# A change to a kernel

A Trainium2 kernel in Tile for eight cores. Each change is traced through the code before it is run; then its result is given, and at the end why.

## The inputs

From the reference program:

~~~python
kernel_name = 'mk_adaln_d1_jaxref_r8_2bd802'
~~~

The reference program's inputs, by name, type and shape, before any split over the cores:

~~~text
L0_attn_x: bfloat16 [8, 512, 128]
L0_attn_Wqkv: bfloat16 [384, 128]
L0_attn_bqkv: bfloat16 [384]
L0_attn_Wout: bfloat16 [128, 128]
L0_attn_bout: bfloat16 [128]
L0_attn_gamma: bfloat16 [128]
L0_attn_beta: bfloat16 [128]
L0_ffn_ln1_w: bfloat16 [128]
L0_ffn_ln1_b: bfloat16 [128]
L0_ffn_w_qkv: bfloat16 [128, 384]
L0_ffn_w_proj: bfloat16 [128, 128]
L0_ffn_ln2_w: bfloat16 [128]
L0_ffn_ln2_b: bfloat16 [128]
L0_ffn_gate_w: bfloat16 [128, 8]
L0_ffn_gate_b: bfloat16 [8]
L0_ffn_w1: bfloat16 [8, 128, 512]
L0_ffn_w2: bfloat16 [8, 512, 128]
L0_c: bfloat16 [8, 128]
L0_wmod: bfloat16 [128, 768]
~~~

## The kernel

This version passes the check below.

~~~python
import numpy as np
import concourse.bass as bass
import concourse.tile as tile
from concourse import mybir
F32 = mybir.dt.float32
BF = mybir.dt.bfloat16
FH = mybir.dt.float16
U32 = mybir.dt.uint32
A = mybir.AluOpType
AF = mybir.ActivationFunctionType
PSUM = bass.MemoryType.PSUM
P = 128
NT = 4
H = 16
HE = 8
NE = 8
ROWS_A = ["bq", "bk", "bv", "bout", "gamma", "beta"]
ROWS_B = ["ln2w", "ln2b", "gate_b"]
RI = {n: i for rows in (ROWS_A, ROWS_B) for i, n in enumerate(rows)}
NR = len(ROWS_A)
SHIFT = 72.0
def input_shard_spec():
    ax = ("core_a", "core_b", "hbm")
    return {"L0_attn_x": (ax, None, None), "L0_c": (ax, None)}
def _consts():
    ident = np.eye(P, dtype=np.float32)
    causal = np.triu(np.ones((64, 64), np.float32))
    causal = np.concatenate([causal, causal], axis=0)
    m16 = (np.arange(P)[:, None] // HE == np.arange(H)[None, :]).astype(np.float32)
    hm = np.repeat(m16.reshape(P, 4, 4).sum(1), P, axis=1)
    bd = np.repeat(m16, HE + 1, axis=1)
    code = np.concatenate([ident * (e + 1) - 1 for e in range(NE)], axis=1)
    iota8 = np.tile(np.arange(NE, dtype=np.float32), (P, 1))
    sel = np.zeros((NR, NR, P), np.float32)
    for r in range(NR):
        sel[r, r] = 1
    f = lambda *t: np.concatenate(t, axis=1).astype(np.float16)
    return f(ident), f(sel.reshape(NR, -1)), f(causal, hm, bd), f(iota8, code)
def kernel(tc, ins, outs):
    nc = tc.nc
    out = outs[0]
    I = {k[3:]: v for k, v in ins.items()}
    x, c = I["attn_x"], I["c"]
    tabs = [nc.inline_tensor(t, name=n) for t, n in zip(_consts(), ("t_id", "t_sel", "t_mask", "t_code"))]
    from contextlib import ExitStack
    with ExitStack() as st:
        cp = st.enter_context(tc.tile_pool(name="cp", bufs=1))
        wk = st.enter_context(tc.tile_pool(name="wk", bufs=3))
        sp = st.enter_context(tc.tile_pool(name="sp", bufs=2, space=PSUM))
        ap = st.enter_context(tc.tile_pool(name="ap", bufs=2, space=PSUM))
        mp = st.enter_context(tc.tile_pool(name="mp", bufs=2, space=PSUM))
        def load(shape, dt, name, src, eng=nc.sync):
            t = cp.tile(shape, dt, name=name)
            eng.dma_start(out=t[:], in_=src)
            return t
        def row(v, r=1):
            return v[:].rearrange("(r d) -> r d", r=r)
        def col(v):
            return v.rearrange("(p o) -> p o", o=1)
        veca = cp.tile([len(ROWS_A), P], BF, name="veca")
        vecb = cp.tile([len(ROWS_B), P], BF, name="vecb")
        nc.gpsimd.memset(vecb[:], 0.0)
        xt = load([P, NT, P], BF, "xt", x[0].rearrange("(t p) d -> p t d", p=P))
        ident_t = load([P, P], FH, "ident", tabs[0][:], nc.scalar)
        ccol = load([P, 1], BF, "ccol", col(c[0]), nc.scalar)
        wq_n = load([P, 3, P], BF, "wq_n", I["attn_Wqkv"].rearrange("(j p) d -> p j d", p=P))
        wmod = load([P, 6 * P], BF, "wmod", I["wmod"][:], nc.scalar)
        nc.sync.dma_start(out=veca[0:3, :], in_=row(I["attn_bqkv"], 3))
        sel_t = load([NR, NR * P], FH, "sel_t", tabs[1][:], nc.scalar)
        nc.sync.dma_start(out=veca[3:4, :], in_=row(I["attn_bout"]))
        nc.sync.dma_start(out=veca[4:5, :], in_=row(I["attn_gamma"]))
        nc.sync.dma_start(out=veca[5:6, :], in_=row(I["attn_beta"]))
        masks = load([P, P * 4 + 64 + 144], FH, "masks", tabs[2][:])
        wo_n = load([P, P], BF, "wo_n", I["attn_Wout"][:])
        lncol = cp.tile([P, 2], BF, name="lncol")
        nc.sync.dma_start(out=lncol[:, 0:1], in_=col(I["ffn_ln1_w"]))
        nc.sync.dma_start(out=lncol[:, 1:2], in_=col(I["ffn_ln1_b"]))
        w2qkv = load([P, 3 * P], BF, "w2qkv", I["ffn_w_qkv"][:])
        wproj = load([P, P], BF, "wproj", I["ffn_w_proj"][:])
        nc.sync.dma_start(out=vecb[0:1, :], in_=row(I["ffn_ln2_w"]))
        nc.sync.dma_start(out=vecb[1:2, :], in_=row(I["ffn_ln2_b"]))
        nc.sync.dma_start(out=vecb[2:3, 0:NE], in_=row(I["ffn_gate_b"]))
        gw = load([P, NE], BF, "gw", I["ffn_gate_w"][:])
        codes = load([P, NE + NE * P], FH, "codes", tabs[3][:])
        w1 = load([P, NE, 512], BF, "w1", I["ffn_w1"].rearrange("e d h -> d e h"))
        w2 = cp.tile([P, 4, NE, P], BF, name="w2")
        for cc in range(4):
            nc.sync.dma_start(out=w2[:, cc], in_=I["ffn_w2"][:, cc * P:(cc + 1) * P, :].rearrange("e p d -> p e d"))
        ident = ident_t[:]
        def sel(r, n=P):
            k = len(ROWS_A) if r in ROWS_A else len(ROWS_B)
            return sel_t[0:k, RI[r] * P:RI[r] * P + n]
        causal = masks[:, 0:64]
        hmd = masks[:, 64:64 + 512].rearrange("p (j t) -> p j t", j=4)
        bd = masks[:, 576:576 + 144]
        iota8 = codes[:, 0:NE]
        code = codes[:, NE:NE + NE * P]
        identb = cp.tile([P, P], BF, name="identb")
        nc.vector.tensor_copy(out=identb[:], in_=ident)
        nhalf = cp.tile([P, 4], F32, name="nhalf")
        nc.gpsimd.memset(nhalf[:], -0.5)
        def mtile(shape, dt=F32):
            return mp.tile(shape, dt, name="m")
        th = cp.tile([P, 1], F32, name="th")
        nc.scalar.activation(th[:], ccol[:], AF.Tanh, scale=0.5)
        sc = cp.tile([P, 1], FH, name="sc")
        nc.vector.scalar_tensor_tensor(out=sc[:], in0=th[:], scalar=1.0, in1=ccol[:], op0=A.add, op1=A.mult)
        wT_p = mtile([P, 3, P], BF)
        for j in range(3):
            nc.tensor.transpose(wT_p[:, j, :], wq_n[:, j, :], identb[:])
        wT = cp.tile([P, 3, P], BF, name="wT")
        nc.scalar.copy(wT[:], wT_p[:])
        modT = mtile([P, 2])
        for j in range(2):
            nc.tensor.matmul(modT[:, j:j + 1], wmod[:, j * P:(j + 1) * P], sc[:], start=(j == 0), stop=(j == 1))
        mods = cp.tile([P, 2], F32, name="mods")
        nc.vector.tensor_scalar(out=mods[:, 0:1], in0=modT[:, 0:1], scalar1=0.5, scalar2=None, op0=A.mult)
        nc.vector.tensor_scalar(out=mods[:, 1:2], in0=modT[:, 1:2], scalar1=0.5, scalar2=1.0, op0=A.mult, op1=A.add)
        scb = cp.tile([P, P], FH, name="scb")
        nc.gpsimd.tensor_copy(out=scb[:], in_=sc[:, 0:1].to_broadcast([P, P]))
        woT = cp.tile([P, P], BF, name="woT")
        mb = cp.tile([P, 4, P], F32, name="mb")
        gg = cp.tile([P, 2, P], F32, name="gg")
        sg = cp.tile([P, 2, P], F32, name="sg")
        gam = cp.tile([P, P], F32, name="gam")
        gbe = cp.tile([P, P], F32, name="gbe")
        cb1 = cp.tile([P, P], F32, name="cb1")
        xb = cp.tile([P, NT, P], F32, name="xb")
        vb = cp.tile([P, 2, P], F32, name="vb")
        def setup2():
            wo_p = mtile([P, P], BF)
            nc.tensor.transpose(wo_p[:], wo_n[:], identb[:])
            nc.scalar.copy(woT[:], wo_p[:])
            mb_p = mtile([P, 4, P])
            nc.tensor.matmul(mb_p[:], scb[:], wmod[:, 2 * P:6 * P], start=True, stop=True)
            nc.scalar.activation(mb[:], mb_p[:], AF.Copy, scale=0.5)
            gsrc = mb[:, 0:4:3, :]
            nc.gpsimd.tensor_scalar(out=sg[:], in0=gsrc, scalar1=0.0, scalar2=2.0, op0=A.is_ge, op1=A.mult)
            nc.gpsimd.tensor_scalar(out=sg[:], in0=sg[:], scalar1=-1.0, scalar2=1.0, op0=A.add, op1=A.mult)
            nc.gpsimd.tensor_tensor(out=gg[:], in0=sg[:], in1=gsrc, op=A.mult)
            nc.gpsimd.tensor_scalar(out=gg[:], in0=gg[:], scalar1=0.25, scalar2=None, op0=A.max)
            nc.gpsimd.tensor_tensor(out=gg[:], in0=sg[:], in1=gg[:], op=A.mult)
            va = wk.tile([P, 2, P], F32, name="va")
            va_p = mtile([P, 2, P])
            for k, r in enumerate(("gamma", "beta")):
                nc.tensor.matmul(va_p[:, k, :], sel(r), veca[:], start=(k == 0), stop=(k == 1))
            nc.scalar.copy(va[:], va_p[:])
            nc.gpsimd.tensor_tensor(out=gam[:], in0=gg[:, 0, :], in1=va[:, 0, :], op=A.mult)
            nc.gpsimd.tensor_tensor(out=gbe[:], in0=gg[:, 0, :], in1=va[:, 1, :], op=A.mult)
            for i in range(NT):
                nc.gpsimd.tensor_tensor(out=xb[:, i, :], in0=xt[:, i, :], in1=gbe[:], op=A.add)
            nc.gpsimd.tensor_scalar(out=cb1[:], in0=mb[:, 2, :], scalar1=1.0, scalar2=1.0, op0=A.add, op1=A.mult)
        def setup3():
            vb_p = mtile([P, 2, P])
            for k, r in enumerate(("ln2w", "ln2b")):
                nc.tensor.matmul(vb_p[:, k, :], sel(r), vecb[:], start=(k == 0), stop=(k == 1))
            nc.scalar.copy(vb[:], vb_p[:])
        def ln_stats(src, eps=1e-5):
            s6 = wk.tile([P, 6], F32, name="s6")
            nc.vector.bn_stats(out=s6[:], in_=src)
            mv = wk.tile([P, 2], F32, name="mv")
            nc.vector.bn_aggr(out=mv[:], in_=s6[:])
            ve = wk.tile([P, 1], F32, name="ve")
            nc.gpsimd.tensor_scalar(out=ve[:], in0=mv[:, 1:2], scalar1=eps, scalar2=None, op0=A.add)
            rs = wk.tile([P, 1], F32, name="rs")
            nc.gpsimd.tensor_tensor(out=rs[:], in0=ve[:], in1=nhalf[:, 0:1], op=A.pow)
            return mv[:, 0:1], rs[:]
        hT = cp.tile([P, NT, P], FH, name="hT")
        qk = cp.tile([P, NT, 2, P], FH, name="qk")
        vones = cp.tile([P, NT, H, 9], FH, name="vones")
        nc.gpsimd.memset(vones[:, :, :, 8:9], 1.0)
        v2 = cp.tile([P, NT, H, 9], FH, name="v2")
        nc.gpsimd.memset(v2[:, :, :, 8:9], 1.0)
        ktok = cp.tile([P, NT, P], FH, name="ktok")
        x1 = cp.tile([P, NT, P], F32, name="x1")
        h2 = cp.tile([P, NT, P], F32, name="h2")
        h2h = cp.tile([P, NT, P], FH, name="h2h")
        q2 = cp.tile([P, NT, P], FH, name="q2")
        k2m = cp.tile([P, NT, 4, P], FH, name="k2m")
        kr = cp.tile([P, 4], F32, name="kr")
        pt = cp.tile([P, NT, NT, H, P], BF, name="pt")
        fin = cp.tile([P, NT, P], BF, name="fin")
        def stage_a(i, mid=None):
            mu, rs = ln_stats(xt[:, i, :])
            xh = wk.tile([P, P], FH, name="xh")
            nc.vector.tensor_scalar(out=xh[:], in0=xt[:, i, :], scalar1=mu, scalar2=rs, op0=A.subtract, op1=A.mult)
            xT = mtile([P, P], FH)
            nc.tensor.transpose(xT[:], xh[:], ident)
            nc.vector.tensor_scalar(out=hT[:, i, :], in0=xT[:], scalar1=mods[:, 1:2], scalar2=mods[:, 0:1], op0=A.mult, op1=A.add)
            if mid:
                mid()
            qkp = mtile([P, 3, P])
            for j, r in enumerate(("bq", "bk")):
                nc.tensor.matmul(qkp[:, j, :], wT[:, j, :], hT[:, i, :], start=(j == 0), stop=False)
                nc.tensor.matmul(qkp[:, j, :], veca[:], sel(r), start=False, stop=False)
            nc.tensor.matmul(qkp[:, 2, :], hT[:, i, :], wT[:, 2, :], start=False, stop=False)
            nc.tensor.matmul(qkp[:, 2, :], sel("bv"), veca[:], start=False, stop=True)
            ee = wk.tile([P, 2, P], F32, name="ee")
            nc.scalar.activation(ee[:], qkp[:, 0:2, :], AF.Exp)
            rr = wk.tile([P, 2, P], F32, name="rr")
            nc.vector.tensor_scalar(out=rr[:], in0=qkp[:, 0:2, :], scalar1=0.0, scalar2=1e-4, op0=A.max, op1=A.add)
            nc.vector.scalar_tensor_tensor(out=qk[:, i], in0=ee[:], scalar=1.0, in1=rr[:], op0=A.min, op1=A.add)
            nc.scalar.copy(vones[:, i, :, 0:8], qkp[:, 2, :].rearrange("p (h f) -> p h f", h=H))
            km = wk.tile([P, 4, P], FH, name="km")
            nc.vector.tensor_tensor(out=km[:], in0=qk[:, i, 1, None, :].to_broadcast([P, 4, P]), in1=hmd, op=A.mult)
            kT = mtile([P, P], FH)
            nc.tensor.transpose(kT[:], qk[:, i, 1, :], ident)
            nc.scalar.copy(ktok[:, i, :], kT[:])
            am = wk.tile([P, 4, 4, 64], BF, name="am", bufs=2)
            for half in range(2):
                sps = sp.tile([P, 2, 8, 64], F32, name="s")
                for s in range(2):
                    for j in range(4):
                        for g2 in range(2):
                            g = 2 * half + g2
                            nc.tensor.matmul(sps[64 * s:64 * s + 64, g2, j, :], km[32 * g:32 * g + 32, j, 64 * s:64 * s + 64],
                                             qk[32 * g:32 * g + 32, i, 0, 64 * s:64 * s + 64], start=True, stop=True)
                nc.vector.tensor_tensor(out=am[:, 2 * half:2 * half + 2], in0=sps[:, :, 0:4, :],
                                        in1=causal[:, None, None, :].to_broadcast([P, 2, 4, 64]), op=A.mult)
            av = ap.tile([P, H, 9], F32, name="acc")
            ss = [1] if i == 0 else [0, 1]
            kv = mtile([P, 2, 144])
            for s in ss:
                for t in range(i):
                    nc.tensor.matmul(kv[:, s, :], ktok[:, t, :], vones[:, t].rearrange("p h f -> p (h f)"), start=(s == ss[0] and t == 0), stop=False)
                if s == 1:
                    nc.tensor.matmul(kv[:, 1, :], ktok[0:64, i, :], vones[0:64, i].rearrange("p h f -> p (h f)"), start=(i == 0), stop=True)
            kvs = wk.tile([P, 2, 144], BF, name="kvs")
            nc.vector.tensor_tensor(out=kvs[:, ss[0]:2, :], in0=kv[:, ss[0]:2, :], in1=bd[:, None, :].to_broadcast([P, len(ss), 144]), op=A.mult)
            for s in range(2):
                r = slice(64 * s, 64 * s + 64)
                if s in ss:
                    nc.tensor.matmul(av[r].rearrange("p h f -> p (h f)"), qk[:, i, 0, r], kvs[:, s, :], start=True, stop=False)
                for h in range(H):
                    nc.tensor.matmul(av[r, h, :], am[r, h // 4, h % 4, :], vones[r, i, h, :], start=(s not in ss and h == 0), stop=(h == H - 1))
            den = wk.tile([P, H], F32, name="den")
            nc.vector.tensor_scalar(out=den[:], in0=av[:, :, 8], scalar1=1e-4 * 8 ** 0.5, scalar2=None, op0=A.add)
            nc.vector.reciprocal(out=den[:], in_=den[:])
            ao = wk.tile([P, H, HE], FH, name="ao")
            nc.vector.tensor_tensor(out=ao[:], in0=av[:, :, 0:8], in1=den[:, :, None].to_broadcast([P, H, HE]), op=A.mult)
            aT_p = mtile([P, P], FH)
            nc.tensor.transpose(aT_p[:], ao[:].rearrange("p h f -> p (h f)"), ident)
            aT = wk.tile([P, P], FH, name="aT")
            nc.vector.tensor_copy(out=aT[:], in_=aT_p[:])
            op = mtile([P, P])
            nc.tensor.matmul(op[:], aT[:], woT[:], start=True, stop=False)
            nc.tensor.matmul(op[:], sel("bout"), veca[:], start=False, stop=True)
            mu, rs = ln_stats(op[:])
            t1 = wk.tile([P, P], F32, name="t1")
            nc.vector.scalar_tensor_tensor(out=t1[:], in0=op[:], scalar=mu, in1=gam[:], op0=A.subtract, op1=A.mult)
            nc.vector.scalar_tensor_tensor(out=x1[:, i, :], in0=t1[:], scalar=rs, in1=xb[:, i, :], op0=A.mult, op1=A.add)
            mu, rs = ln_stats(x1[:, i, :])
            t2 = wk.tile([P, P], F32, name="t2")
            nc.vector.scalar_tensor_tensor(out=t2[:], in0=x1[:, i, :], scalar=mu, in1=cb1[:], op0=A.subtract, op1=A.mult)
            nc.vector.scalar_tensor_tensor(out=h2[:, i, :], in0=t2[:], scalar=rs, in1=mb[:, 1, :], op0=A.mult, op1=A.add)
            nc.gpsimd.tensor_copy(out=h2h[:, i, :], in_=h2[:, i, :])
            mu, rs = ln_stats(h2[:, i, :])
            hh = wk.tile([P, P], FH, name="hh")
            nc.vector.tensor_scalar(out=hh[:], in0=h2[:, i, :], scalar1=mu, scalar2=rs, op0=A.subtract, op1=A.mult)
            hhT = mtile([P, P], FH)
            nc.tensor.transpose(hhT[:], hh[:], ident)
            xnT = wk.tile([P, P], FH, name="xnT")
            nc.vector.tensor_scalar(out=xnT[:], in0=hhT[:], scalar1=lncol[:, 0:1], scalar2=lncol[:, 1:2], op0=A.mult, op1=A.add)
            qp = mtile([P, 3, P])
            nc.tensor.matmul(qp[:, 0, :], w2qkv[:, 0:P], xnT[:], start=True, stop=False)
            nc.tensor.matmul(qp[:, 1, :], w2qkv[:, P:2 * P], xnT[:], start=False, stop=False)
            nc.tensor.matmul(qp[:, 2, :], xnT[:], w2qkv[:, 2 * P:3 * P], start=False, stop=True)
            if i == 0:
                ksum = wk.tile([P, 1], F32, name="ksum")
                nc.vector.tensor_reduce(out=ksum[:], in_=qp[:, 1, :], axis=mybir.AxisListType.X, op=A.add)
                nc.vector.tensor_scalar(out=kr[:, 0:1], in0=ksum[:], scalar1=1.0 / P, scalar2=None, op0=A.mult)
            kc = wk.tile([P, P], FH, name="kc")
            nc.vector.tensor_scalar(out=kc[:], in0=qp[:, 1, :], scalar1=kr[:, 0:1], scalar2=None, op0=A.subtract)
            nc.vector.tensor_tensor(out=k2m[:, i], in0=kc[:, None, :].to_broadcast([P, 4, P]), in1=hmd, op=A.mult)
            nc.vector.tensor_copy(out=q2[:, i, :], in_=qp[:, 0, :])
            nc.vector.tensor_copy(out=v2[:, i, :, 0:8], in_=qp[:, 2, :].rearrange("p (h f) -> p h f", h=H))
        def block(kt, qt):
            for half in range(2):
                sps = sp.tile([P, 2, 4, P], F32, name="s")
                for j in range(4):
                    for g2 in range(2):
                        g = half * 2 + g2
                        nc.tensor.matmul(sps[:, g2, j, :], k2m[32 * g:32 * g + 32, kt, j, :], q2[32 * g:32 * g + 32, qt, :], start=True, stop=True)
                nc.scalar.activation(pt[:, qt, kt, 8 * half:8 * half + 8, :], sps[:].rearrange("p a b q -> p (a b) q"), AF.Exp, bias=-SHIFT, scale=8 ** -0.5)
        def stage_b(i, cc):
            acc = ap.tile([P, H, 9], F32, name="acc")
            for kt in range(NT):
                for h in range(H):
                    nc.tensor.matmul(acc[:, h, :], pt[:, i, kt, h, :], v2[:, kt, h, :], start=(kt == 0 and h == 0), stop=(kt == NT - 1 and h == H - 1))
            den = wk.tile([P, H], F32, name="den")
            nc.vector.reciprocal(out=den[:], in_=acc[:, :, 8])
            ao = wk.tile([P, H, HE], FH, name="ao")
            nc.vector.tensor_tensor(out=ao[:], in0=acc[:, :, 0:8], in1=den[:, :, None].to_broadcast([P, H, HE]), op=A.mult)
            aT_p = mtile([P, P], FH)
            nc.tensor.transpose(aT_p[:], ao[:].rearrange("p h f -> p (h f)"), ident)
            aT = wk.tile([P, P], FH, name="aT")
            nc.vector.tensor_copy(out=aT[:], in_=aT_p[:])
            h3 = ap.tile([P, P], F32, name="acc")
            nc.tensor.matmul(h3[:], aT[:], wproj[:], start=True, stop=False)
            nc.tensor.matmul(h3[:], ident, h2h[:, i, :], start=False, stop=True)
            mu, rs = ln_stats(h3[:])
            t3 = wk.tile([P, P], F32, name="t3")
            nc.vector.scalar_tensor_tensor(out=t3[:], in0=h3[:], scalar=mu, in1=vb[:, 0, :], op0=A.subtract, op1=A.mult)
            xn = wk.tile([P, P], FH, name="xn")
            nc.vector.scalar_tensor_tensor(out=xn[:], in0=t3[:], scalar=rs, in1=vb[:, 1, :], op0=A.mult, op1=A.add)
            xT_p = mtile([P, P], FH)
            nc.tensor.transpose(xT_p[:], xn[:], ident)
            xT = wk.tile([P, P], FH, name="xT3")
            nc.vector.tensor_copy(out=xT[:], in_=xT_p[:])
            lg = mtile([P, NE])
            nc.tensor.matmul(lg[:], xT[:], gw[:], start=True, stop=False)
            nc.tensor.matmul(lg[:], sel("gate_b"), vecb[:, 0:NE], start=False, stop=True)
            lgs = wk.tile([P, NE], F32, name="lgs")
            nc.vector.tensor_copy(out=lgs[:], in_=lg[:])
            mx = wk.tile([P, 8], F32, name="mx")
            nc.vector.max(out=mx[:], in_=lgs[:])
            ix = wk.tile([P, 8], U32, name="ix")
            nc.vector.max_index(out=ix[:], in_max=mx[:], in_values=lgs[:])
            ixf = wk.tile([P, 1], F32, name="ixf")
            nc.vector.tensor_copy(out=ixf[:], in_=ix[:, 0:1])
            dg = wk.tile([P, NE, P], FH, name="dg")
            nc.vector.tensor_scalar(out=dg[:].rearrange("p e t -> p (e t)"), in0=code, scalar1=ixf[:, 0:1], scalar2=0.5, op0=A.is_equal, op1=A.mult)
            oh = wk.tile([P, NE], F32, name="oh")
            nc.vector.tensor_scalar(out=oh[:], in0=iota8, scalar1=ixf[:, 0:1], scalar2=None, op0=A.is_equal)
            xm = wk.tile([P, NE, P], FH, name="xm")
            for hf in range(2):
                xmp = mtile([P, 4, P])
                nc.tensor.matmul(xmp[:], xn[:], dg[:, 4 * hf:4 * hf + 4, :], start=True, stop=True)
                if hf == 0:
                    nc.vector.tensor_copy(out=xm[:, 0:4, :], in_=xmp[:])
                else:
                    nc.scalar.copy(xm[:, 4:8, :], xmp[:])
            hp = mtile([P, 4, P])
            for ch in range(4):
                for e in range(NE):
                    nc.tensor.matmul(hp[:, ch, :], w1[:, e, ch * P:(ch + 1) * P], xm[:, e, :], start=(ch == 0 and e == 0), stop=(ch == 3 and e == NE - 1))
            g = wk.tile([P, 4, P], BF, name="g")
            sq = wk.tile([P, 4, P], F32, name="sq")
            nc.scalar.activation(sq[:], hp[:], AF.Square, scale=2.0)
            nc.vector.tensor_scalar(out=sq[:], in0=sq[:], scalar1=0.044715, scalar2=1.0, op0=A.mult, op1=A.add)
            nc.vector.tensor_tensor(out=sq[:], in0=sq[:], in1=hp[:], op=A.mult)
            nc.scalar.activation(sq[:], sq[:], AF.Tanh, scale=2 * 0.7978845608028654)
            nc.vector.scalar_tensor_tensor(out=g[:], in0=sq[:], scalar=1.0, in1=hp[:], op0=A.add, op1=A.mult)
            ym = wk.tile([P, NE, P], BF, name="ym")
            for hf in range(2):
                yq = mtile([P, 4, P])
                for ch in range(4):
                    nc.tensor.matmul(yq[:], g[:, ch, :], w2[:, ch, 4 * hf:4 * hf + 4, :], start=(ch == 0), stop=(ch == 3))
                nc.vector.tensor_tensor(out=ym[:, 4 * hf:4 * hf + 4, :], in0=yq[:], in1=oh[:, 4 * hf:4 * hf + 4, None].to_broadcast([P, 4, P]), op=A.mult)
            h3 = ap.tile([P, P], F32, name="acc")
            nc.tensor.matmul(h3[:], aT[:], wproj[:], start=True, stop=False)
            nc.tensor.matmul(h3[:], ident, h2h[:, i, :], start=False, stop=False)
            for e in range(NE):
                nc.tensor.matmul(h3[:], ident, ym[:, e, :], start=False, stop=(e == NE - 1))
            t4 = wk.tile([P, P], F32, name="t4")
            nc.vector.tensor_tensor(out=t4[:], in0=h3[:], in1=gg[:, 1, :], op=A.mult)
            nc.vector.tensor_tensor(out=fin[:, i, :], in0=t4[:], in1=x1[:, i, :], op=A.add)
            cc.remote_dma_broadcast_einops(every[:, i], fin[:, i, :], remote_sem=cc.sems[i], repeat="R p f -> S p R f")
            cc.wait_inc(cc.sems[i], 16, acquire=[every[:, i]])
            nc.sync.dma_start(out=out[:, i * P:(i + 1) * P, :].rearrange("r p d -> p r d"), in_=every[:, i])
        stage_a(0, setup2)
        setup3()
        for i in range(1, NT):
            stage_a(i)
        for i in range(NT):
            for kt in range(i + 1):
                if max(kt, i) < NT - 1:
                    block(kt, i)
            for qt in range(i):
                if i < NT - 1:
                    block(i, qt)
        every = cp.tile([P, NT, 8, P], BF, name="every")
        with tc.collective(replica_groups=[list(range(8))], shared_outs=[every[:]], sems=NT) as cc:
            for qt in range(NT):
                for kt in range(NT):
                    if max(kt, qt) == NT - 1:
                        block(kt, qt)
                if qt > 0:
                    stage_b(qt - 1, cc)
            stage_b(NT - 1, cc)
~~~

## The check

Each version is built for the chip and then run in the instruction-level simulator with its race detector on. The run must end, and the outputs must be finite and agree with the reference within bounds. A version can fail by a data race, a semaphore race, a deadlock, NaN or inf, wrong values, a read of memory that it has not written, or a refusal by the build. The simulator fills memory that was never written with NaN and refuses most reads of bytes that still belong to an earlier tile. Tile gives a tile its slot at its first write; tiles of one tag take their slots in the order in which the code first writes them, while other ready work may be reordered; a deadlock over slots is found when the kernel is built.

## Change 1, to the kernel above

~~~diff
--- before.py
+++ after.py
@@ -34,8 +34,15 @@
     sel = np.zeros((NR, NR, P), np.float32)
     for r in range(NR):
         sel[r, r] = 1
+    eps = np.float32(1e-4 * 8 ** 0.5)
+    hi = np.float16(eps)
+    e2 = np.zeros((NR, H, HE + 1), np.float32)
+    e2[0, :, HE] = hi
+    e2[1, :, HE] = eps - np.float32(hi)
+    ones2 = np.zeros((NR, P), np.float32)
+    ones2[0:2] = 1
     f = lambda *t: np.concatenate(t, axis=1).astype(np.float16)
-    return f(ident), f(sel.reshape(NR, -1)), f(causal, hm, bd), f(iota8, code)
+    return f(ident), f(sel.reshape(NR, -1), e2.reshape(NR, -1), ones2), f(causal, hm, bd), f(iota8, code)
 def kernel(tc, ins, outs):
     nc = tc.nc
     out = outs[0]
@@ -45,10 +52,9 @@
     from contextlib import ExitStack
     with ExitStack() as st:
         cp = st.enter_context(tc.tile_pool(name="cp", bufs=1))
-        wk = st.enter_context(tc.tile_pool(name="wk", bufs=3))
+        wk = st.enter_context(tc.tile_pool(name="wk", bufs=4))
         sp = st.enter_context(tc.tile_pool(name="sp", bufs=2, space=PSUM))
-        ap = st.enter_context(tc.tile_pool(name="ap", bufs=2, space=PSUM))
-        mp = st.enter_context(tc.tile_pool(name="mp", bufs=2, space=PSUM))
+        mp = st.enter_context(tc.tile_pool(name="mp", bufs=4, space=PSUM))
         def load(shape, dt, name, src, eng=nc.sync):
             t = cp.tile(shape, dt, name=name)
             eng.dma_start(out=t[:], in_=src)
@@ -66,7 +72,7 @@
         wq_n = load([P, 3, P], BF, "wq_n", I["attn_Wqkv"].rearrange("(j p) d -> p j d", p=P))
         wmod = load([P, 6 * P], BF, "wmod", I["wmod"][:], nc.scalar)
         nc.sync.dma_start(out=veca[0:3, :], in_=row(I["attn_bqkv"], 3))
-        sel_t = load([NR, NR * P], FH, "sel_t", tabs[1][:], nc.scalar)
+        sel_t = load([NR, NR * P + 144 + P], FH, "sel_t", tabs[1][:], nc.scalar)
         nc.sync.dma_start(out=veca[3:4, :], in_=row(I["attn_bout"]))
         nc.sync.dma_start(out=veca[4:5, :], in_=row(I["attn_gamma"]))
         nc.sync.dma_start(out=veca[5:6, :], in_=row(I["attn_beta"]))
@@ -90,6 +96,8 @@
         def sel(r, n=P):
             k = len(ROWS_A) if r in ROWS_A else len(ROWS_B)
             return sel_t[0:k, RI[r] * P:RI[r] * P + n]
+        epsr = sel_t[0:2, NR * P:NR * P + 144]
+        ones2 = sel_t[0:2, NR * P + 144:NR * P + 144 + P]
         causal = masks[:, 0:64]
         hmd = masks[:, 64:64 + 512].rearrange("p (j t) -> p j t", j=4)
         bd = masks[:, 576:576 + 144]
@@ -97,6 +105,8 @@
         code = codes[:, NE:NE + NE * P]
         identb = cp.tile([P, P], BF, name="identb")
         nc.vector.tensor_copy(out=identb[:], in_=ident)
+        lncf = cp.tile([P, 2], F32, name="lncf")
+        nc.gpsimd.tensor_copy(out=lncf[:], in_=lncol[:])
         nhalf = cp.tile([P, 4], F32, name="nhalf")
         nc.gpsimd.memset(nhalf[:], -0.5)
         def mtile(shape, dt=F32):
@@ -180,15 +190,15 @@
         kr = cp.tile([P, 4], F32, name="kr")
         pt = cp.tile([P, NT, NT, H, P], BF, name="pt")
         fin = cp.tile([P, NT, P], BF, name="fin")
-        def stage_a(i, mid=None):
+        def stage_a(i):
             mu, rs = ln_stats(xt[:, i, :])
+            yield 1.5
             xh = wk.tile([P, P], FH, name="xh")
             nc.vector.tensor_scalar(out=xh[:], in0=xt[:, i, :], scalar1=mu, scalar2=rs, op0=A.subtract, op1=A.mult)
             xT = mtile([P, P], FH)
             nc.tensor.transpose(xT[:], xh[:], ident)
-            nc.vector.tensor_scalar(out=hT[:, i, :], in0=xT[:], scalar1=mods[:, 1:2], scalar2=mods[:, 0:1], op0=A.mult, op1=A.add)
-            if mid:
-                mid()
+            nc.scalar.activation(hT[:, i, :], xT[:], AF.Identity, scale=mods[:, 1:2], bias=mods[:, 0:1])
+            yield 1.2
             qkp = mtile([P, 3, P])
             for j, r in enumerate(("bq", "bk")):
                 nc.tensor.matmul(qkp[:, j, :], wT[:, j, :], hT[:, i, :], start=(j == 0), stop=False)
@@ -197,15 +207,17 @@
             nc.tensor.matmul(qkp[:, 2, :], sel("bv"), veca[:], start=False, stop=True)
             ee = wk.tile([P, 2, P], F32, name="ee")
             nc.scalar.activation(ee[:], qkp[:, 0:2, :], AF.Exp)
+            nc.scalar.copy(vones[:, i, :, 0:8], qkp[:, 2, :].rearrange("p (h f) -> p h f", h=H))
             rr = wk.tile([P, 2, P], F32, name="rr")
             nc.vector.tensor_scalar(out=rr[:], in0=qkp[:, 0:2, :], scalar1=0.0, scalar2=1e-4, op0=A.max, op1=A.add)
             nc.vector.scalar_tensor_tensor(out=qk[:, i], in0=ee[:], scalar=1.0, in1=rr[:], op0=A.min, op1=A.add)
-            nc.scalar.copy(vones[:, i, :, 0:8], qkp[:, 2, :].rearrange("p (h f) -> p h f", h=H))
+            yield 1.6
             km = wk.tile([P, 4, P], FH, name="km")
             nc.vector.tensor_tensor(out=km[:], in0=qk[:, i, 1, None, :].to_broadcast([P, 4, P]), in1=hmd, op=A.mult)
             kT = mtile([P, P], FH)
             nc.tensor.transpose(kT[:], qk[:, i, 1, :], ident)
             nc.scalar.copy(ktok[:, i, :], kT[:])
+            yield 0.6
             am = wk.tile([P, 4, 4, 64], BF, name="am", bufs=2)
             for half in range(2):
                 sps = sp.tile([P, 2, 8, 64], F32, name="s")
@@ -217,7 +229,6 @@
                                              qk[32 * g:32 * g + 32, i, 0, 64 * s:64 * s + 64], start=True, stop=True)
                 nc.vector.tensor_tensor(out=am[:, 2 * half:2 * half + 2], in0=sps[:, :, 0:4, :],
                                         in1=causal[:, None, None, :].to_broadcast([P, 2, 4, 64]), op=A.mult)
-            av = ap.tile([P, H, 9], F32, name="acc")
             ss = [1] if i == 0 else [0, 1]
             kv = mtile([P, 2, 144])
             for s in ss:
@@ -227,43 +238,52 @@
                     nc.tensor.matmul(kv[:, 1, :], ktok[0:64, i, :], vones[0:64, i].rearrange("p h f -> p (h f)"), start=(i == 0), stop=True)
             kvs = wk.tile([P, 2, 144], BF, name="kvs")
             nc.vector.tensor_tensor(out=kvs[:, ss[0]:2, :], in0=kv[:, ss[0]:2, :], in1=bd[:, None, :].to_broadcast([P, len(ss), 144]), op=A.mult)
+            yield 1.6
+            av = mtile([P, H, 9])
+            avf = av[:].rearrange("p h f -> p (h f)")
+            nc.tensor.matmul(avf, ones2, epsr, start=True, stop=False)
             for s in range(2):
                 r = slice(64 * s, 64 * s + 64)
                 if s in ss:
-                    nc.tensor.matmul(av[r].rearrange("p h f -> p (h f)"), qk[:, i, 0, r], kvs[:, s, :], start=True, stop=False)
+                    nc.tensor.matmul(avf[r], qk[:, i, 0, r], kvs[:, s, :], start=False, stop=False)
                 for h in range(H):
-                    nc.tensor.matmul(av[r, h, :], am[r, h // 4, h % 4, :], vones[r, i, h, :], start=(s not in ss and h == 0), stop=(h == H - 1))
+                    nc.tensor.matmul(av[r, h, :], am[r, h // 4, h % 4, :], vones[r, i, h, :], start=False, stop=(h == H - 1))
             den = wk.tile([P, H], F32, name="den")
-            nc.vector.tensor_scalar(out=den[:], in0=av[:, :, 8], scalar1=1e-4 * 8 ** 0.5, scalar2=None, op0=A.add)
-            nc.vector.reciprocal(out=den[:], in_=den[:])
+            nc.vector.reciprocal(out=den[:], in_=av[:, :, 8])
             ao = wk.tile([P, H, HE], FH, name="ao")
             nc.vector.tensor_tensor(out=ao[:], in0=av[:, :, 0:8], in1=den[:, :, None].to_broadcast([P, H, HE]), op=A.mult)
+            yield 1.4
             aT_p = mtile([P, P], FH)
             nc.tensor.transpose(aT_p[:], ao[:].rearrange("p h f -> p (h f)"), ident)
             aT = wk.tile([P, P], FH, name="aT")
-            nc.vector.tensor_copy(out=aT[:], in_=aT_p[:])
+            nc.scalar.copy(aT[:], aT_p[:])
             op = mtile([P, P])
             nc.tensor.matmul(op[:], aT[:], woT[:], start=True, stop=False)
             nc.tensor.matmul(op[:], sel("bout"), veca[:], start=False, stop=True)
+            yield 1.0
             mu, rs = ln_stats(op[:])
             t1 = wk.tile([P, P], F32, name="t1")
             nc.vector.scalar_tensor_tensor(out=t1[:], in0=op[:], scalar=mu, in1=gam[:], op0=A.subtract, op1=A.mult)
+            yield 1.5
             nc.vector.scalar_tensor_tensor(out=x1[:, i, :], in0=t1[:], scalar=rs, in1=xb[:, i, :], op0=A.mult, op1=A.add)
             mu, rs = ln_stats(x1[:, i, :])
             t2 = wk.tile([P, P], F32, name="t2")
             nc.vector.scalar_tensor_tensor(out=t2[:], in0=x1[:, i, :], scalar=mu, in1=cb1[:], op0=A.subtract, op1=A.mult)
+            yield 1.8
             nc.vector.scalar_tensor_tensor(out=h2[:, i, :], in0=t2[:], scalar=rs, in1=mb[:, 1, :], op0=A.mult, op1=A.add)
+            mu, rs = ln_stats(h2[:, i, :])
             nc.gpsimd.tensor_copy(out=h2h[:, i, :], in_=h2[:, i, :])
-            mu, rs = ln_stats(h2[:, i, :])
+            yield 1.8
             hh = wk.tile([P, P], FH, name="hh")
             nc.vector.tensor_scalar(out=hh[:], in0=h2[:, i, :], scalar1=mu, scalar2=rs, op0=A.subtract, op1=A.mult)
             hhT = mtile([P, P], FH)
             nc.tensor.transpose(hhT[:], hh[:], ident)
             xnT = wk.tile([P, P], FH, name="xnT")
-            nc.vector.tensor_scalar(out=xnT[:], in0=hhT[:], scalar1=lncol[:, 0:1], scalar2=lncol[:, 1:2], op0=A.mult, op1=A.add)
+            nc.scalar.activation(xnT[:], hhT[:], AF.Identity, scale=lncf[:, 0:1], bias=lncf[:, 1:2])
+            yield 1.3
             qp = mtile([P, 3, P])
-            nc.tensor.matmul(qp[:, 0, :], w2qkv[:, 0:P], xnT[:], start=True, stop=False)
-            nc.tensor.matmul(qp[:, 1, :], w2qkv[:, P:2 * P], xnT[:], start=False, stop=False)
+            nc.tensor.matmul(qp[:, 1, :], w2qkv[:, P:2 * P], xnT[:], start=True, stop=False)
+            nc.tensor.matmul(qp[:, 0, :], w2qkv[:, 0:P], xnT[:], start=False, stop=False)
             nc.tensor.matmul(qp[:, 2, :], xnT[:], w2qkv[:, 2 * P:3 * P], start=False, stop=True)
             if i == 0:
                 ksum = wk.tile([P, 1], F32, name="ksum")
@@ -271,9 +291,10 @@
                 nc.vector.tensor_scalar(out=kr[:, 0:1], in0=ksum[:], scalar1=1.0 / P, scalar2=None, op0=A.mult)
             kc = wk.tile([P, P], FH, name="kc")
             nc.vector.tensor_scalar(out=kc[:], in0=qp[:, 1, :], scalar1=kr[:, 0:1], scalar2=None, op0=A.subtract)
+            nc.scalar.copy(q2[:, i, :], qp[:, 0, :])
             nc.vector.tensor_tensor(out=k2m[:, i], in0=kc[:, None, :].to_broadcast([P, 4, P]), in1=hmd, op=A.mult)
-            nc.vector.tensor_copy(out=q2[:, i, :], in_=qp[:, 0, :])
-            nc.vector.tensor_copy(out=v2[:, i, :, 0:8], in_=qp[:, 2, :].rearrange("p (h f) -> p h f", h=H))
+            nc.scalar.copy(v2[:, i, :, 0:8], qp[:, 2, :].rearrange("p (h f) -> p h f", h=H))
+            yield 1.0
         def block(kt, qt):
             for half in range(2):
                 sps = sp.tile([P, 2, 4, P], F32, name="s")
@@ -282,8 +303,10 @@
                         g = half * 2 + g2
                         nc.tensor.matmul(sps[:, g2, j, :], k2m[32 * g:32 * g + 32, kt, j, :], q2[32 * g:32 * g + 32, qt, :], start=True, stop=True)
                 nc.scalar.activation(pt[:, qt, kt, 8 * half:8 * half + 8, :], sps[:].rearrange("p a b q -> p (a b) q"), AF.Exp, bias=-SHIFT, scale=8 ** -0.5)
+                yield 1.0
         def stage_b(i, cc):
-            acc = ap.tile([P, H, 9], F32, name="acc")
+            last = i >= NT - 1
+            acc = mtile([P, H, 9])
             for kt in range(NT):
                 for h in range(H):
                     nc.tensor.matmul(acc[:, h, :], pt[:, i, kt, h, :], v2[:, kt, h, :], start=(kt == 0 and h == 0), stop=(kt == NT - 1 and h == H - 1))
@@ -291,16 +314,19 @@
             nc.vector.reciprocal(out=den[:], in_=acc[:, :, 8])
             ao = wk.tile([P, H, HE], FH, name="ao")
             nc.vector.tensor_tensor(out=ao[:], in0=acc[:, :, 0:8], in1=den[:, :, None].to_broadcast([P, H, HE]), op=A.mult)
+            yield 2.4
             aT_p = mtile([P, P], FH)
             nc.tensor.transpose(aT_p[:], ao[:].rearrange("p h f -> p (h f)"), ident)
             aT = wk.tile([P, P], FH, name="aT")
             nc.vector.tensor_copy(out=aT[:], in_=aT_p[:])
-            h3 = ap.tile([P, P], F32, name="acc")
+            h3 = mtile([P, P])
             nc.tensor.matmul(h3[:], aT[:], wproj[:], start=True, stop=False)
             nc.tensor.matmul(h3[:], ident, h2h[:, i, :], start=False, stop=True)
+            yield 1.0
             mu, rs = ln_stats(h3[:])
             t3 = wk.tile([P, P], F32, name="t3")
             nc.vector.scalar_tensor_tensor(out=t3[:], in0=h3[:], scalar=mu, in1=vb[:, 0, :], op0=A.subtract, op1=A.mult)
+            yield 1.5
             xn = wk.tile([P, P], FH, name="xn")
             nc.vector.scalar_tensor_tensor(out=xn[:], in0=t3[:], scalar=rs, in1=vb[:, 1, :], op0=A.mult, op1=A.add)
             xT_p = mtile([P, P], FH)
@@ -310,18 +336,13 @@
             lg = mtile([P, NE])
             nc.tensor.matmul(lg[:], xT[:], gw[:], start=True, stop=False)
             nc.tensor.matmul(lg[:], sel("gate_b"), vecb[:, 0:NE], start=False, stop=True)
-            lgs = wk.tile([P, NE], F32, name="lgs")
-            nc.vector.tensor_copy(out=lgs[:], in_=lg[:])
+            yield 1.2
             mx = wk.tile([P, 8], F32, name="mx")
-            nc.vector.max(out=mx[:], in_=lgs[:])
+            nc.vector.max(out=mx[:], in_=lg[:])
             ix = wk.tile([P, 8], U32, name="ix")
-            nc.vector.max_index(out=ix[:], in_max=mx[:], in_values=lgs[:])
-            ixf = wk.tile([P, 1], F32, name="ixf")
-            nc.vector.tensor_copy(out=ixf[:], in_=ix[:, 0:1])
+            nc.vector.max_index(out=ix[:], in_max=mx[:], in_values=lg[:])
             dg = wk.tile([P, NE, P], FH, name="dg")
-            nc.vector.tensor_scalar(out=dg[:].rearrange("p e t -> p (e t)"), in0=code, scalar1=ixf[:, 0:1], scalar2=0.5, op0=A.is_equal, op1=A.mult)
-            oh = wk.tile([P, NE], F32, name="oh")
-            nc.vector.tensor_scalar(out=oh[:], in0=iota8, scalar1=ixf[:, 0:1], scalar2=None, op0=A.is_equal)
+            nc.vector.tensor_scalar(out=dg[:].rearrange("p e t -> p (e t)"), in0=code, scalar1=ix[:, 0:1], scalar2=None, op0=A.is_equal)
             xm = wk.tile([P, NE, P], FH, name="xm")
             for hf in range(2):
                 xmp = mtile([P, 4, P])
@@ -330,51 +351,79 @@
                     nc.vector.tensor_copy(out=xm[:, 0:4, :], in_=xmp[:])
                 else:
                     nc.scalar.copy(xm[:, 4:8, :], xmp[:])
+            oh = wk.tile([P, NE], F32, name="oh")
+            nc.vector.tensor_scalar(out=oh[:], in0=iota8, scalar1=ix[:, 0:1], scalar2=1.0 if last else 0.5, op0=A.is_equal, op1=A.mult)
+            yield 2.0
             hp = mtile([P, 4, P])
             for ch in range(4):
                 for e in range(NE):
                     nc.tensor.matmul(hp[:, ch, :], w1[:, e, ch * P:(ch + 1) * P], xm[:, e, :], start=(ch == 0 and e == 0), stop=(ch == 3 and e == NE - 1))
             g = wk.tile([P, 4, P], BF, name="g")
-            sq = wk.tile([P, 4, P], F32, name="sq")
-            nc.scalar.activation(sq[:], hp[:], AF.Square, scale=2.0)
-            nc.vector.tensor_scalar(out=sq[:], in0=sq[:], scalar1=0.044715, scalar2=1.0, op0=A.mult, op1=A.add)
-            nc.vector.tensor_tensor(out=sq[:], in0=sq[:], in1=hp[:], op=A.mult)
-            nc.scalar.activation(sq[:], sq[:], AF.Tanh, scale=2 * 0.7978845608028654)
-            nc.vector.scalar_tensor_tensor(out=g[:], in0=sq[:], scalar=1.0, in1=hp[:], op0=A.add, op1=A.mult)
+            yield 2.2
+            if last:
+                nc.scalar.activation(g[:], hp[:], AF.Gelu_apprx_tanh)
+            else:
+                sq = wk.tile([P, 4, P], F32, name="sq")
+                nc.scalar.activation(sq[:], hp[:], AF.Square)
+                nc.vector.scalar_tensor_tensor(out=sq[:], in0=sq[:], scalar=1.0 / 0.044715, in1=hp[:], op0=A.add, op1=A.mult)
+                nc.scalar.activation(sq[:], sq[:], AF.Tanh, scale=0.044715 * 0.7978845608028654)
+                nc.vector.scalar_tensor_tensor(out=g[:], in0=sq[:], scalar=1.0, in1=hp[:], op0=A.add, op1=A.mult)
+            yield 1.5
             ym = wk.tile([P, NE, P], BF, name="ym")
             for hf in range(2):
                 yq = mtile([P, 4, P])
                 for ch in range(4):
                     nc.tensor.matmul(yq[:], g[:, ch, :], w2[:, ch, 4 * hf:4 * hf + 4, :], start=(ch == 0), stop=(ch == 3))
-                nc.vector.tensor_tensor(out=ym[:, 4 * hf:4 * hf + 4, :], in0=yq[:], in1=oh[:, 4 * hf:4 * hf + 4, None].to_broadcast([P, 4, P]), op=A.mult)
-            h3 = ap.tile([P, P], F32, name="acc")
-            nc.tensor.matmul(h3[:], aT[:], wproj[:], start=True, stop=False)
-            nc.tensor.matmul(h3[:], ident, h2h[:, i, :], start=False, stop=False)
+                if hf == 0:
+                    nc.vector.tensor_tensor(out=ym[:, 0:4, :], in0=yq[:], in1=oh[:, 0:4, None].to_broadcast([P, 4, P]), op=A.mult)
+                else:
+                    nc.scalar.activation(ym[:, 4:8, :], yq[:], AF.Copy, scale=1.0 if last else 0.5)
+            yield 2.4
+            mo = mtile([P, P])
+            nc.tensor.matmul(mo[:], aT[:], wproj[:], start=True, stop=False)
+            nc.tensor.matmul(mo[:], ident, h2h[:, i, :], start=False, stop=False)
             for e in range(NE):
-                nc.tensor.matmul(h3[:], ident, ym[:, e, :], start=False, stop=(e == NE - 1))
+                nc.tensor.matmul(mo[:], ident if e < 4 else dg[:, e, :], ym[:, e, :], start=False, stop=(e == NE - 1))
             t4 = wk.tile([P, P], F32, name="t4")
-            nc.vector.tensor_tensor(out=t4[:], in0=h3[:], in1=gg[:, 1, :], op=A.mult)
+            nc.vector.tensor_tensor(out=t4[:], in0=mo[:], in1=gg[:, 1, :], op=A.mult)
             nc.vector.tensor_tensor(out=fin[:, i, :], in0=t4[:], in1=x1[:, i, :], op=A.add)
             cc.remote_dma_broadcast_einops(every[:, i], fin[:, i, :], remote_sem=cc.sems[i], repeat="R p f -> S p R f")
             cc.wait_inc(cc.sems[i], 16, acquire=[every[:, i]])
             nc.sync.dma_start(out=out[:, i * P:(i + 1) * P, :].rearrange("r p d -> p r d"), in_=every[:, i])
-        stage_a(0, setup2)
-        setup3()
-        for i in range(1, NT):
-            stage_a(i)
-        for i in range(NT):
-            for kt in range(i + 1):
-                if max(kt, i) < NT - 1:
-                    block(kt, i)
-            for qt in range(i):
-                if i < NT - 1:
-                    block(i, qt)
+            yield 1.0
+        done = set()
+        def blocks(todo, mark=None):
+            for kt, qt in todo:
+                yield from block(kt, qt)
+                done.add((kt, qt))
+        def merge(tasks):
+            tasks = [[t, k, need, g] for k, (t, need, g) in enumerate(tasks)]
+            while tasks:
+                ready = [tk for tk in tasks if all(n in done for n in tk[2])]
+                tk = min(ready)
+                late = [o for o in tasks if o not in ready]
+                try:
+                    tk[0] += next(tk[3])
+                except StopIteration:
+                    tasks.remove(tk)
+                for o in late:
+                    if o[0] < tk[0]:
+                        o[0] = tk[0]
+        def a_done(i):
+            yield from stage_a(i)
+            done.add(i)
+        def once(fn):
+            fn()
+            yield 1.0
         every = cp.tile([P, NT, 8, P], BF, name="every")
+        A0, SK = 16.0, 4.5
         with tc.collective(replica_groups=[list(range(8))], shared_outs=[every[:]], sems=NT) as cc:
-            for qt in range(NT):
-                for kt in range(NT):
-                    if max(kt, qt) == NT - 1:
-                        block(kt, qt)
-                if qt > 0:
-                    stage_b(qt - 1, cc)
-            stage_b(NT - 1, cc)
+            tasks = [(SK * i, [], a_done(i)) for i in range(NT)]
+            tasks += [(2.6, [], once(setup2)), (10.0, [], once(setup3))]
+            for n in range(NT - 1):
+                tasks.append((A0 + SK * n, [n], blocks([(k, n) for k in range(n + 1)] + [(n, q) for q in range(n)])))
+            tb = A0 + SK * (NT - 1)
+            for q in range(NT):
+                tasks.append((tb + 1.9 * q, [NT - 1], blocks([(k, q) for k in range(NT) if max(k, q) == NT - 1])))
+                tasks.append((tb + 1.9 * (q + 1) + (6.0 if q == NT - 1 else 0), [(k, q) for k in range(NT)], stage_b(q, cc)))
+            merge(tasks)
~~~

### Trace

1. The hunks in order.
- `_consts`: the `sel` table grows by `e2` (144 columns) and `ones2` (128).
- Pools: `wk` goes from 3 to 4 buffers, `ap` is removed, `mp` goes from 2 to 4.
- `sel_t` is widened; `epsr`, `ones2` and `lncf` are new.
- `stage_a` becomes a generator; some PSUM reads move to ScalarE; `av` takes tag `m` and is seeded by a matmul; `qp` regions swap order.
- `block` and `stage_b` become generators; `ix` feeds comparisons directly, `dg` is unscaled, the gelu is rescaled, and half of `ym` is masked through `dg`.
- `merge` interleaves everything inside the collective.

2. Constants. `sel` takes 768 columns, `e2` the next 144, `ones2` the last 128. The slices `NR * P:NR * P + 144` and the following 128 match, and the load shape 1040 matches. eps is 2.83e-4; `hi` has fp16 spacing 2.4e-7, and the residual fits a subnormal to about 3e-8. The two rows add back to eps.

3. Space. PSUM: `s` is 4 KiB a tile, 2 banks times 2; `m` is at most 2 KiB (`[P, 4, P]` fp32), 1 bank times 4. That is exactly 8 banks. SBUF: `wk` holds 18304 B per set at 32 B padding, `am` aside. Four sets are 73216, plus `am` 4096, gives 77312. `cp` has `pt` 65536, `w1`, `w2`, `every` 24576, and the rest 39168: 129280. The total is 206592 against about 208 KiB, leaving about 6,200 B. It fits.

4. Does interleaving put a read before its write? Local times in `stage_a` are 0, 1.5, 2.7, 4.3, 4.9, 6.5, 7.9, 8.9, 10.4, 12.2, 14.0, 15.3. `setup2` runs at 2.6; stage 0 first reads `woT` at 7.9 and `gam` at 8.9. `setup3` at 10.0 writes `vb` long before `stage_b`. Stage 1 starts at 4.5 and reads `ktok[:, 0]` in its segment at 9.4; stage 0 wrote it at 4.3. `kr` is written by stage 0 at 15.3 and first read elsewhere at 19.8. Stage 3 starts at 13.5 and reads tokens 0 to 2 at 18.4; stage 2 wrote its keys at 13.3.

5. Are the blocks complete before `stage_b`? `done` holds ints from `a_done` and pairs from `blocks`. For q=0, (0,0), (1,0), (2,0) come from n=0, 1, 2, and (3,0) from the last group. For q=3 all four pairs come from the last group. `n in done` in `merge` holds `stage_b` back until all have been emitted. `min(ready)` never compares past `k`, which is unique, and the stages make progress without needs, so `ready` is not empty.

6. Can slots form a cycle? Most `m` tiles are written and consumed inside one segment. Held across a yield are `op`, `h3`, `lg` and `hp`. A cycle over tag `m` alone needs all four slots held while a tile in code order waits. With `stage_b` starts about 1.9 apart, `hp` is held over local 8.1 to 10.3, `lg` over 4.9 to 6.1, `h3` over 2.4 to 3.4. At local 9 of the first, the second (7.1) holds nothing and the third (5.2) holds `lg`: two held. Around 10.2 the first two hold `hp`: again two. In the four `stage_a` tasks only `op` is held, for 1.0, with starts 4.5 apart. A slot keeps circulating.

7. `wk` tags. In `stage_b`, `aT`, `dg` and `oh` live until late, but there are only four such stages and four buffers; the `aT` tiles of `stage_a` were used at `op[:]` before. `am` has 2 buffers, held from 4.9 to 6.5, before the next stage's 9.4. `rs` and `mv` are held by each stage for one segment at a time. No cycle appears.

8. The seeded `av`. `nc.tensor.matmul(avf, ones2, epsr, start=True, stop=False)` covers 128 partitions and 144 columns, so it clears the bank's bits in all four quadrants and sets every column. Later matmuls have `start=False` and accumulate, as the Trainium skill's PSUM page describes. Row tiles: `ones2` sits on rows 0-1; could it collide with `am[64:128]` on rows 64-127 in the same bank? The collision that the PSUM page gives is between row tiles of one tiling mode, and this pair differs in both sizes: `ones2` has K = 2 and M = 128, `am[64:128]` has K = 64 and M = 64.

9. `qp`: region 1 starts and clears the bits; regions 0 and 2 then find them clear and overwrite. ScalarE and VectorE both read `qp` and `qkp`; same-bank accesses of two engines are serialized by Tile.

10. Operands. `Identity` takes fp32 `[P, 1]` scale and bias; `mods` and `lncf` are fp32, and `lncf` is copied after the two `lncol` DMAs in the code. `nc.vector.max` and `max_index` read `lg` from PSUM with only one PSUM tensor input, eight wide. Is `ix[:, 0:1]` as uint32 a legal scalar? The Trainium skill's scalar-operand page says a pointer scalar is read at its own dtype and converted to fp32, (u)int32 among the probed types. Values 0 to 7 are exact. One pointer scalar per instruction, so no dtype conflict.

11. Values. `dg` is now 1 on the diagonal at the chosen expert, so `hp` is h rather than h/2. (h² + 1/0.044715)·h·0.044715·0.79788 is the tanh argument, and `g` is 2·gelu. For the first half `oh` carries 0.5. For experts 4-7 `ym` is 0.5·yq unmasked, and `dg[:, e, :]` as stationary is a diagonal token mask. On the last stage gelu is direct, and both factors are 1.0. All agree.

12. Collective. The kernel has no branch on the core, so broadcasts and `wait_inc(cc.sems[i], 16` come in the same order on every core, each with its own semaphore. `every` is allocated before the context. Earlier stages touch none of it.

13. Weighing: no fault was followed to a failure. The riskiest new access is the accumulation of `av` over a seeded bank, closed by the `start=True` matmul that spans all partitions and columns. Less settled are the uint32 scalar and slot pressure, closed by the conversion rule and the count of two held. The forecast is that the version passes.

Verdict before the run: it passes the check (chance of passing: 80 in 100).

### Result

The version passed the check.

## Why change 1 passed

A near version deadlocked:

~~~text
concourse.bass_interp.DeadlockException: Deadlock detected!
Tile aT_1762 (needed by I-1763, InstTensorCopy from kernel.py::321) is waiting for a slot of tag 'aT' (without tag= or offset=, a tile's tag is its name) of pool 'wk' (bufs=3); all of that tag's slots are held by aT_1263, aT_1379, aT_1440.
If the tiles on a line above must be live at the same time, raise bufs= for their tag or give some of them another tag.
Core 0, ins I-1765, InstMatmult from kernel.py::323 deadlocked waiting for instruction I-1763, InstTensorCopy from kernel.py::321 to complete in instruction I-1765
[cut]
~~~

From that version to this one (the hunks that bear on the fault; one other is left out):

~~~diff
--- before.py
+++ after.py
@@ -53,5 +53,5 @@
     with ExitStack() as st:
         cp = st.enter_context(tc.tile_pool(name="cp", bufs=1))
-        wk = st.enter_context(tc.tile_pool(name="wk", bufs=3))
+        wk = st.enter_context(tc.tile_pool(name="wk", bufs=4))
         sp = st.enter_context(tc.tile_pool(name="sp", bufs=2, space=PSUM))
         mp = st.enter_context(tc.tile_pool(name="mp", bufs=4, space=PSUM))
@@ -392,15 +392,25 @@
             nc.sync.dma_start(out=out[:, i * P:(i + 1) * P, :].rearrange("r p d -> p r d"), in_=every[:, i])
             yield 1.0
-        def blocks(todo):
+        done = set()
+        def blocks(todo, mark=None):
             for kt, qt in todo:
                 yield from block(kt, qt)
+                done.add((kt, qt))
         def merge(tasks):
-            tasks = [[t, k, g] for k, (t, g) in enumerate(tasks)]
+            tasks = [[t, k, need, g] for k, (t, need, g) in enumerate(tasks)]
             while tasks:
-                tk = min(tasks)
+                ready = [tk for tk in tasks if all(n in done for n in tk[2])]
+                tk = min(ready)
+                late = [o for o in tasks if o not in ready]
                 try:
-                    tk[0] += next(tk[2])
+                    tk[0] += next(tk[3])
                 except StopIteration:
                     tasks.remove(tk)
+                for o in late:
+                    if o[0] < tk[0]:
+                        o[0] = tk[0]
+        def a_done(i):
+            yield from stage_a(i)
+            done.add(i)
         def once(fn):
             fn()
@@ -409,12 +419,11 @@
         A0, SK = 16.0, 4.5
         with tc.collective(replica_groups=[list(range(8))], shared_outs=[every[:]], sems=NT) as cc:
-            early = [(kt, qt) for n in range(NT - 1) for kt, qt in [(k, n) for k in range(n + 1)] + [(n, q) for q in range(n)]]
-            tasks = [(SK * i, stage_a(i)) for i in range(NT)]
-            tasks += [(2.6, once(setup2)), (10.0, once(setup3))]
+            tasks = [(SK * i, [], a_done(i)) for i in range(NT)]
+            tasks += [(2.6, [], once(setup2)), (10.0, [], once(setup3))]
             for n in range(NT - 1):
-                tasks.append((A0 + SK * n, blocks([(k, n) for k in range(n + 1)] + [(n, q) for q in range(n)])))
+                tasks.append((A0 + SK * n, [n], blocks([(k, n) for k in range(n + 1)] + [(n, q) for q in range(n)])))
             tb = A0 + SK * (NT - 1)
             for q in range(NT):
-                tasks.append((tb + 1.9 * q, blocks([(k, q) for k in range(NT) if max(k, q) == NT - 1])))
-                tasks.append((tb + 1.9 * (q + 1) + (6.0 if q == NT - 1 else 0), stage_b(q, cc)))
+                tasks.append((tb + 1.9 * q, [NT - 1], blocks([(k, q) for k in range(NT) if max(k, q) == NT - 1])))
+                tasks.append((tb + 1.9 * (q + 1) + (6.0 if q == NT - 1 else 0), [(k, q) for k in range(NT)], stage_b(q, cc)))
             merge(tasks)
~~~

The tightest place is tag `aT` of pool `wk`. In `stage_b`, `aT` is written before the first `h3` matmul and read again at `mo`, so it lives across seven yields. By the yields the write falls in the segment at local 2.4 and the last read at 14.2. Tasks that overlap can therefore have all four `stage_b` tiles live at once, and `wk` with `bufs=4` has a slot for each. The `aT` tiles of `stage_a` are last read at `op`, in the segment that writes them.

The near version had `bufs=3`. Its nominal starts are 31.4, 33.3, 35.2 and 43.1. The fourth `aT` is emitted at 45.5, the first task's `mo` at 45.6, so the fourth comes first. The message says the same: `aT_1762` waits, three others hold every slot, and matmul I-1765 waits for copy I-1763. Only `stage_b` writes `aT` with `nc.vector.tensor_copy`; the three holders are those of the first three tasks, none of which has come to its `mo` in code order. I-1765 is the first write of the fourth `h3`. `h3` and `mo` share tag `m`, whose tiles are first written in code order, so the `mo` that would free a slot is stuck behind I-1765.

The `need` lists close a second gap, which no run shows: by the old times `stage_b(0)` came at 31.4, before the second half of block (2,0) at 32.0 wrote its part of `pt`.

The trace in hindsight. The forecast was right. Step 7 decided it: "there are only four such stages and four buffers". Step 5 closed the order of blocks before `stage_b`, and step 3's sums recount to 206592 B.

Step 6 is false in "With `stage_b` starts about 1.9 apart": the nominal starts are 31.4, 33.3, 35.2 and 43.1, so the last gap is 7.9. Followed through `merge`, the `need` lists move the first start to 34.7 and the second and third both to 37.1. Its count of two fails with it: from 42.8 to 43.2 the first task's `hp` and two `lg` tiles are held, three of four slots, which still leaves one to circulate.

Step 13 ranks the seeded `av` as the riskiest access; the near version's message points to `aT`. The pass settles in the simulator the doubt about the uint32 scalar `ix[:, 0:1]`; slot pressure on tag `m` and the space sum were settled when the kernel was built. It does not settle the scalar on the chip.

To carry over. When generators interleave stages, list the tiles that stay live across yields, and compare the time of the last stage's first write with the first stage's last read against `bufs` of that tag. Check too that every block a stage reads has been emitted before it.
